# A change to a kernel

A Trainium2 kernel in raw Bass. Each change is traced through the code before it is run; then its result is given, and at the end why.

## The inputs

From the reference program:

~~~python
kernel_name = 'mk_seq_postln_d1_jaxref_r8_f9eae1'
_drawn_inputs = setup_inputs
def setup_inputs(seed: int=0):
    np.random.seed(seed)
    _w = jnp.asarray
    def _L0_attn_setup():
        import jax, jax.numpy as jnp
        import numpy as np
        import math
        B, S, HID = (2, 500, 128)
        H, W, STRIDE = (16, 64, 32)
        D = HID // H
        key = jax.random.key(seed)
        ks = jax.random.split(key, 10)
        std = 0.02
        inp = {'hidden_states': jax.random.normal(ks[0], (B, S, HID), dtype=jnp.float32), 'Wq': jax.random.normal(ks[1], (HID, HID), dtype=jnp.float32) * std, 'bq': jnp.zeros((HID,), dtype=jnp.float32), 'Wk': jax.random.normal(ks[2], (HID, HID), dtype=jnp.float32) * std, 'bk': jnp.zeros((HID,), dtype=jnp.float32), 'Wv': jax.random.normal(ks[3], (HID, HID), dtype=jnp.float32) * std, 'bv': jnp.zeros((HID,), dtype=jnp.float32), 'Wo': jax.random.normal(ks[4], (HID, HID), dtype=jnp.float32) * std, 'bo': jnp.zeros((HID,), dtype=jnp.float32), 'pos_bias': jax.random.normal(ks[5], (H, W, W), dtype=jnp.float32) * std}
        return inp
    _L0_attn_in = _L0_attn_setup()
    def _L0_ffn_setup():
        import jax, jax.numpy as jnp
        import numpy as np
        TOP_K = 2
        key = jax.random.key(seed)
        k0, k1, k2, k3, k4 = jax.random.split(key, 5)
        B, S, D, H, E = (4, 256, 128, 256, 8)
        x = jax.random.normal(k0, (B, S, D), dtype=jnp.float32)
        router_w = jax.random.normal(k1, (E, D), dtype=jnp.float32) * D ** (-0.5)
        w_gate = jax.random.normal(k2, (E, D, H), dtype=jnp.float32) * D ** (-0.5)
        w_up = jax.random.normal(k3, (E, D, H), dtype=jnp.float32) * D ** (-0.5)
        w_down = jax.random.normal(k4, (E, H, D), dtype=jnp.float32) * H ** (-0.5)
        return {'x': x, 'router_w': router_w, 'w_gate': w_gate, 'w_up': w_up, 'w_down': w_down}
    _L0_ffn_in = _L0_ffn_setup()
    _d = {'L0_attn_hidden_states': _L0_attn_in['hidden_states'], 'L0_attn_Wq': _L0_attn_in['Wq'], 'L0_attn_bq': _L0_attn_in['bq'], 'L0_attn_Wk': _L0_attn_in['Wk'], 'L0_attn_bk': _L0_attn_in['bk'], 'L0_attn_Wv': _L0_attn_in['Wv'], 'L0_attn_bv': _L0_attn_in['bv'], 'L0_attn_Wo': _L0_attn_in['Wo'], 'L0_attn_bo': _L0_attn_in['bo'], 'L0_attn_pos_bias': _L0_attn_in['pos_bias'], 'L0_ffn_router_w': _L0_ffn_in['router_w'], 'L0_ffn_w_gate': _L0_ffn_in['w_gate'], 'L0_ffn_w_up': _L0_ffn_in['w_up'], 'L0_ffn_w_down': _L0_ffn_in['w_down']}
    _x0 = _d['L0_attn_hidden_states']
    _d['L0_attn_hidden_states'] = jax.random.normal(jax.random.fold_in(jax.random.key(seed), 1), (32, 256, 128), dtype=_x0.dtype)
    del _x0
    return _d
def setup_inputs(seed=0):
    import zlib
    import numpy as np
    out = dict(_drawn_inputs(seed))
    spreads = {'L0_attn_bq': (0.0, 0.8),
     'L0_attn_bk': (0.0, 2.0),
     'L0_attn_bv': (0.0, 0.1),
     'L0_attn_bo': (0.0, 0.1)}
    factors = {'L0_attn_Wq': 7.716, 'L0_attn_Wk': 7.525, 'L0_attn_pos_bias': 26.638}
    for name, (base, spread) in spreads.items():
        noise = np.random.default_rng([zlib.crc32(name.encode()), seed]).standard_normal(out[name].shape)
        drawn = base * np.exp(spread * noise) if base else spread * noise
        out[name] = jnp.asarray(drawn.astype(out[name].dtype))
    for name, factor in factors.items():
        out[name] = (out[name] * factor).astype(out[name].dtype)
    return out
~~~

## The kernel

This version passes the check below. Parts that the changes do not touch are left out, as marked.

~~~python
from contextlib import ExitStack
import math
import concourse.bass as bass
from concourse import mybir
F32 = mybir.dt.float32
F32R = mybir.dt.float32r
F16 = mybir.dt.float16
BF16 = mybir.dt.bfloat16
U32 = mybir.dt.uint32
I32 = mybir.dt.int32
ALU = mybir.AluOpType
ACT = mybir.ActivationFunctionType
AX_X = mybir.AxisListType.X
P = 128
B, S, DM = 32, 256, 128
# ... lines 16 to 21 left out
STEPS = B // 2
TOK = 2 * S
TT = TOK // P
CHUNKS = B * S // TOK
HALF = 256
HT = HALF // P
N_TOK = B * S
TOP = 2
ROW = DM + 2
PARTS = N_TOK // HALF
REGION = N_TOK + HALF
FULL = TOP * N_TOK // HALF
SPARE = E - 1
SLOT_CHUNKS = FULL + SPARE
KNOWN = STEPS - 4
# ... lines 37 to 46 left out
UNITS = [(0, 64), (128, 192), (256, 320), (384, 448), (32, 96), (288, 352), (160, 416)]
NU = len(UNITS)
# ... lines 49 to 55 left out
def build(nc, x, wq, bq, wk, bk, wv, bv, wo, bo, bias, bias_t, rw_t, wg, wu, wd, out):
    scratch = nc.dram_tensor("scratch", (2, 2, 4, C, D * G, TOK), F16, kind="Internal").ap()
    slots = nc.dram_tensor("slots", (E * REGION + SPARE * HALF, ROW), F32, kind="Internal").ap()
    results = nc.dram_tensor("results", (TOP * N_TOK + (E + SPARE) * HALF, DM), F32, kind="Internal").ap()
    results_steps = results[0:TOP * N_TOK, :].rearrange("(i p t c) d -> i p (t c d)", t=TT, p=P, c=TOP)
    x_steps = x.rearrange("b s d -> (b s) d").rearrange("(i t p) d -> i p t d", t=TT, p=P)
    out_steps = out.rearrange("b s d -> (b s) d").rearrange("(i p t) d -> i p (t d)", t=TT, p=P)
    with ExitStack() as ctx:
        def sb(name, shape, dt=F32):
            return ctx.enter_context(nc.sbuf_tensor(name, shape, dt))
        def sem(name):
            return ctx.enter_context(nc.semaphore(name))
        bank = [ctx.enter_context(nc.psum_tensor(f"bank{i}", [P, 512], F32)) for i in range(2)]
# ... lines 69 to 72 left out
        ident = sb("ident", [P, P])
# ... lines 74 to 81 left out
        bias_hl = sb("bias_hl", [P, 2, 1024], F16)
        wgu_sb = sb("wgu_sb", [P, E, 2, 2 * HID])
        wd_sb = sb("wd_sb", [P, E, 2, P])
# ... lines 85 to 92 stand in the diff
        attention = ExitStack()
        def sb(name, shape, dt=F32):
            return attention.enter_context(nc.sbuf_tensor(name, shape, dt))
        x_sb = sb("x_sb", [P, 2, TT, P])
        xb_sb = sb("xb_sb", [P, 2, TT, P])
        xt_sb = sb("xt_sb", [P, 2, TOK])
        qk_f = sb("qk_f", [P, 2, TOK])
        qk_hl = sb("qk_hl", [P, 2, 2, TOK], F16)
        v_sb = sb("v_sb", [P, 2, NU, H, 2, D + 1])
        neg_max = sb("neg_max", [P, 2, NU, H])
        maxt_sb = sb("maxt_sb", [NU * H, P], BF16)
        max_rows = sb("max_rows", [P, NU * H, 64], BF16)
# ... lines 105 to 107 left out
        ctxt_sb = sb("ctxt_sb", [P, TOK])
        res = sb("res", [P, TT, P])
        stats = sb("stats", [P, TT, 6])
        mean_var = sb("mean_var", [P, TT, 2])
        ve = sb("ve", [P, TT])
        rstd = sb("rstd", [P, TT])
        tri = sb("tri", [P, P], BF16)
        ones = sb("ones", [P, P], BF16)
        euler = sb("euler", [P, TOP * TT])
        x1t_sb = sb("x1t_sb", [P, TOK])
        logit, top = sb("logit", [P, TT, E]), sb("top", [P, TT, E])
        top_at = sb("top_at", [P, TT, E], U32)
        top_f = sb("top_f", [P, TT, TOP])
        neg_top, expo, expo1 = (sb(n, [P, TOP * TT]) for n in ("neg_top", "expo", "expo1"))
        gate2 = sb("gate2", [P, TT, TOP])
# ... lines 123 to 127 left out
        slot_f = sb("slot_f", [P, TOP * TT])
        def reuse(tile, taken_up, *shape):
            n = math.prod(shape)
            part = tile[:, taken_up[0]:taken_up[0] + n]
            taken_up[0] += n
            return part.rearrange("p (a b) -> p a b", b=shape[1]) if len(shape) == 2 else part
        products_in = ExitStack()
        blocks = products_in.enter_context(nc.sbuf_tensor("blocks", [P, 2, 2, G, 4, TOK], F16))
        stack = products_in.enter_context(nc.sbuf_tensor("stack", [P, 2, 2, G, TOK], F16))
        final_y = blocks[:, 1, :, :, :, :].rearrange("p n g j t -> p (n g j t)").bitcast(F32).rearrange(
            "p (n t c d) -> p n t c d", t=TT, c=TOP, d=DM)
# ... lines 139 to 141 left out
        xin = sb("xin", [P, XBUF, HT, ROW])
        sb("to_blocks_1", [P, 992])
        h_sb = sb("h_sb", [P, HBUF, 2, HALF])
        scaled_sb = sb("scaled_sb", [P, RBUF, HT, DM])
        silu_sb = sb("silu_sb", [P, 2, 2 * HALF])
        fill = sb("fill", [P, E, HT, ROW])
# ... lines 148 to 155 left out
        past = reuse(hl_free, wide, FIRST, E)
        jumps = reuse(xt_free, turned, FIRST, E)
        first_f, expert_k = (reuse(xt_free, turned, FIRST) for _ in range(2))
# ... lines 159 to 165 stand in the diff
        made = sem("made")
        first_constants = sem("first_constants")
        constants = sem("constants")
# ... lines 169 to 185 left out
        st_ready, exp_done, pv_done = sem("st_ready"), sem("exp_done"), sem("pv_done")
# ... lines 187 to 189 left out
        ve_done, rstd_done, x1_done = sem("ve_done"), sem("rstd_done"), sem("x1_done")
# ... lines 191 to 205 left out
        def after(eng, semaphore, count):
            if not isinstance(count, int) or count > 0:
                eng.wait_ge(semaphore, count)
        def settle(eng):
            eng.nop(nofuse=True)
        def there(k):
            return not isinstance(k, int) or k < STEPS
# ... lines 213 to 226 stand in the diff
            return bank[1 if s < 2 * HT * HBUF or s % 2 else 0][:, 0:HALF]
        with nc.Block() as block:
            @block.sync
            def _(sp):
                def load(k, par):
# ... lines 232 to 235 left out
                    sp.dma_start(x_sb[:, par, :, :], x_steps[k]).then_inc(x_in, 16)
# ... lines 237 to 245 left out
                sp.dma_start(b_o[:, :], bo.rearrange("(a d) -> a d", a=1).to_broadcast([P, DM])).then_inc(consts_in, 16)
# ... lines 247 to 250 left out
                def halves_out(k, par):
# ... lines 252 to 255 left out
                    for n in range(2):
                        sp.wait_ge(halves, 4 * k + 2 * n + 2)
                        settle(sp)
                        for c in range(C):
                            part = c % 2 if n == 0 else c // 2
                            sp.dma_start(scratch[par, n, :, c, :, :].rearrange("j r t -> r j t"),
                                         qk_hl[:, n, part, :]).then_inc(scratched, 16)
# ... lines 263 to 320 left out
                def spare_fills():
                    sp.wait_ge(fill_made, 2)
                    settle(sp)
                    for n in range(SPARE):
                        at = E * REGION + n * HALF
                        sp.dma_start(slots[at:at + HALF, :].rearrange("(p t) c -> p t c", p=P),
                                     fill[:, n, :, :]).then_inc(filled, 16)
                def expert_fills():
# ... lines 329 to 331 left out
                    for e in range(E):
                        at = sp.value_load(fill_at[0:1, e:e + 1], min_val=REGION * e, max_val=REGION * e + N_TOK)
                        sp.dma_start(slots[bass.ds(at, HALF), :].rearrange("(p t) c -> p t c", p=P),
                                     fill[:, e, :, :]).then_inc(filled, 16)
                def slots_in(s):
                    after(sp, scaled, s + 1 - XBUF)
                    settle(sp)
                    at = table_value(sp, first_at, s, E * REGION + (SPARE - 1) * HALF)
# ... lines 340 to 351 stand in the diff
                        spare_fills()
                    if s == 30:
# ... lines 354 to 361 left out
            def _(pool):
                count = [0]
                def link(ins):
                    count[0] += 1
                    ins.then_inc(made, 1)
                    pool.wait_ge(made, count[0])
                link(pool.memset(ident[:, :], 0.0))
                link(pool.affine_select(out=ident[:, :], in_=ident[:, :], compare_op=ALU.not_equal, fill=1.0, base=0,
                                        pattern=[[-1, P]], channel_multiplier=1))
                pool.memset(minus_half[:, :], -0.5).then_inc(ident_made, 1)
                link(pool.memset(fold_f[:, :], 0.0))
                for base in (0, 64, -64):
                    link(pool.affine_select(out=fold_f[:, :], in_=fold_f[:, :], compare_op=ALU.not_equal, fill=1.0,
                                            base=base, pattern=[[-1, P]], channel_multiplier=1))
                link(pool.tensor_copy(fold[:, :], fold_f[:, :]))
                link(pool.memset(half[:, :], 1.0))
                link(pool.affine_select(out=half[:, :], in_=half[:, :], compare_op=ALU.is_ge, fill=0.0, base=0,
                                        pattern=[[1, P]], channel_multiplier=-64))
                pool.affine_select(out=half[:, :], in_=half[:, :], compare_op=ALU.is_ge, fill=0.0, base=63,
                                   pattern=[[-1, P]], channel_multiplier=64).then_inc(first_constants, 1)
                pool.wait_ge(first_constants, 1)
                def add_bias(k, par):
# ... lines 384 to 386 left out
                    pool.tensor_tensor(xb_sb[:, par, :, :], x_sb[:, par, :, :],
                                       b_o[:, :].unsqueeze(1).to_broadcast([P, TT, P]), ALU.add).then_inc(xb_ready, 1)
                def split(k):
                    after(pool, scratched, 16 * 2 * C * k)
                    for n in range(2):
# ... lines 392 to 395 left out
                        pool.tensor_tensor(qk_hl[:, n, 1, :], qk_f[:, n, :], qk_hl[:, n, 0, :], ALU.subtract).then_inc(halves, 1)
                def deviation(k):
                    pool.wait_ge(mv_done, k + 1)
                    settle(pool)
                    pool.tensor_scalar(ve[:, :], mean_var[:, :, 1], EPS, None, ALU.add).then_inc(ve_done, 1)
# ... lines 401 to 403 left out
                    pool.tensor_tensor(rstd[:, :], ve[:, :], minus_half[:, :], ALU.pow).then_inc(rstd_done, 1)
# ... lines 405 to 408 left out
                def table_constants():
                    pool.wait_ge(halves, 4 * STEPS)
                    settle(pool)
                    pool.iota(region, pattern=[[REGION, E]], base=0, channel_multiplier=0,
                              allow_small_or_imprecise_dtypes=True).then_inc(table_at, 1)
                    pool.iota(marks, pattern=[[0, E], [HALF, PARTS]], base=HALF, channel_multiplier=0,
                              allow_small_or_imprecise_dtypes=True).then_inc(table_at, 1)
                    pool.iota(upto, pattern=[[1, E], [-1, E]], base=0, channel_multiplier=0,
                              allow_small_or_imprecise_dtypes=True).then_inc(table_at, 1)
                    pool.iota(number, pattern=[[1, FIRST], [0, E]], base=0, channel_multiplier=0,
                              allow_small_or_imprecise_dtypes=True).then_inc(table_at, 1)
                def make_fill():
                    pool.wait_ge(st_ready, NU * (STEPS - 1))
# ... lines 422 to 424 left out
                    pool.iota(fill[:, :, :, DM + 1], pattern=[[HALF, E], [1, HT]], base=TOP * N_TOK + E * HALF,
                              channel_multiplier=HT, allow_small_or_imprecise_dtypes=True).then_inc(fill_made, 1)
                def results_out(s):
                    pool.wait_ge(scaled, s + 1)
                    settle(pool)
# ... lines 430 to 453 stand in the diff
                        link(pool.memset(v_sb[64 * a:64 * a + 64, par, :, :, a, D:D + 1], 1.0))
                pool.memset(euler[:, :], EULER).then_inc(v_cleared, 1)
# ... lines 456 to 459 left out
                link(pool.iota(lane[:, :], pattern=[[1, E]], base=0, channel_multiplier=0,
                               allow_small_or_imprecise_dtypes=True))
                link(pool.iota(counts[:, 1, :], pattern=[[REGION, E]], base=0, channel_multiplier=0,
                               allow_small_or_imprecise_dtypes=True))
# ... lines 464 to 472 stand in the diff
                for n, shares in enumerate(SHARES):
                    for q in range(4):
                        link(pool.tensor_scalar(diag[32 * q:32 * q + 32, q // 2, n, :], fold_f[32 * q:32 * q + 32, 0:64],
                                                shares[q % 2], None, ALU.mult))
# ... lines 477 to 479 left out
                deviation(STEPS - 1)
                for s in range(SLOT_CHUNKS):
                    results_out(s)
# ... lines 483 to 489 stand in the diff
                for n, w in enumerate((w_q, w_k)):
                    act.copy(w[:, :].rearrange("p (r j) -> p r j", j=4),
# ... lines 492 to 494 left out
                def xt_copy(k, par):
                    act.wait_ge(xt_ps, k + 1)
                    after(act, v_ps, 2 * (k - 1))
                    act.copy(xt_sb[:, par, :], bank[1][:, :]).then_inc(xt_ready, 1)
                def qk_copy(k):
                    for n, (b, s) in enumerate(((b_qs, SCALE), (b_k, 1.0))):
                        act.wait_ge(qk_ps, 2 * k + n + 1)
                        after(act, halves, 4 * k - 2 + 2 * n)
                        act.activation(qk_f[:, n, :], bank[n][:, :], ACT.Identity, bias=b[:, :], scale=s).then_inc(qk_copied, 1)
                def v_copy(k, par, n):
                    u0, u1 = ((0, 4), (4, NU))[n]
                    act.wait_ge(v_ps, 2 * k + n + 1)
                    after(act, pv_done, NU * (k - 1))
                    for a in range(2):
                        rows = slice(64 * a, 64 * a + 64)
                        last = act.copy(v_sb[rows, par, u0:u1, :, a, 0:D],
                                        bank[n][rows, 0:(u1 - u0) * P].rearrange("p (u h d) -> p u h d", h=H, d=D))
                    last.then_inc(v_copied, 1)
# ... lines 513 to 524 stand in the diff
                    act.activation(ctxt_sb[:, :], ctx_ps[:, :], ACT.Identity, bias=b_v[:, :], scale=1.0).then_inc(ctxt_ready, 1)
                def step(i, par, first, last):
                    if not first:
                        ctx_copy(i - 1)
                    for u in range(NU):
                        act.wait_ge(st_ready, NU * i + u + 1)
                        after(act, pv_done, NU * i + u - 1)
                        act.activation(prob[:, (par + u) % 2, :], scoret_ps[:, :, :].rearrange("p b c -> p (b c)"),
                                       ACT.Exp).then_inc(exp_done, 1)
                        if u == 0 and there(i + 2):
                            xt_copy(i + 2, par)
                        if u == 1 and there(i + 2):
                            qk_copy(i + 2)
                        if u == 2 and there(i + 1):
                            v_copy(i + 1, 1 - par, 0)
                        if u == 3 and not first:
                            x1_copy(i - 1, 1 - par)
                        if u == 5 and 4 <= i < 4 + E:
                            weights_high(i - 4)
                        if u == 5 and last:
# ... lines 545 to 552 stand in the diff
                    if e == 0:
                        act.wait_ge(w_in, 48)
                    act.copy(wgu_sb[:, e, 0, :].bitcast(F32R), wgu_sb[:, e, 1, :]).then_inc(w_high, 1)
                def expert_of(s):
                    return table_value(act, expert_at, s, E - 1)
                def weights_in(s, e):
                    after(act, up_ps, s + 1 - WBUF)
                    settle(act)
                    act.copy(w_slot[:, s % WBUF, :, :], wgu_sb[:, e, :, :]).then_inc(w_ready, 1)
                def high(s):
# ... lines 563 to 565 left out
                    act.copy(x_hi[:, s % HBUF, :], turned_ps(s)).then_inc(x_high, 1)
# ... lines 567 to 579 left out
                ctx_copy(STEPS - 1)
                high(1)
                weights_in(1, expert_of(1))
                for s in range(SLOT_CHUNKS):
# ... lines 584 to 587 left out
                    silu(s)
                    if s + 2 < SLOT_CHUNKS:
                        high(s + 2)
# ... lines 591 to 598 stand in the diff
                    dve.memset(blocks[:, par, :, :, :, :].rearrange("p n g j t -> p (n g j t)").bitcast(F32),
                               0.0).then_inc(cleared, 1)
                dve.wait_ge(bias_in, 64)
                dve.tensor_copy(bias_hl[:, :, :], prob[:, :, :]).then_inc(dve_made, 1)
                dve.wait_ge(dve_made, 1)
                dve.tensor_tensor(bias_hl[64:128, :, :], prob[64:128, :, :], bias_hl[64:128, :, :],
                                  ALU.subtract).then_inc(dve_made, 1)
                dve.memset(max_rows[:, :, :], 0.0).then_inc(rows_cleared, 1)
                def maximum(k, par, v, ps=score_ps):
                    dve.wait_ge(s_ready, NU * k + v + 1)
                    dve.tensor_reduce(neg_max[:, par, v, :], ps[:, :, :].rearrange("p b (h k) -> p (b h) k", k=W),
                                      AX_X, ALU.max, negate=True).then_inc(max_done, 1)
                def max_copy(k):
                    dve.wait_ge(maxt_ps, k + 1)
                    after(dve, rows_in, 32 * k)
                    dve.tensor_copy(maxt_sb[:, :], bank[0][0:NU * H, 0:P]).then_inc(maxt_ready, 1)
                def normalise(i, par, u):
                    n = NU * i + u
                    dve.wait_ge(pv_done, n + 1)
# ... lines 618 to 621 left out
                    dve.tensor_tensor(o_sb[:, (par + u) % 2, :, :, :].rearrange("p a h d -> p h a d"), o[:, :, :, 0:D],
                                      recip[:, :, :].unsqueeze(3).to_broadcast([P, 8, 2, D]), ALU.mult).then_inc(norm_done, 1)
                def residual(k, par):
                    dve.wait_ge(wo_ps, k + 1)
                    dve.wait_ge(xb_ready, k + 1)
                    after(dve, x1_done, k)
                    dve.tensor_tensor(res[:, :, :], bank[0][:, :].rearrange("p (t d) -> p t d", t=TT), xb_sb[:, par, :, :],
                                      ALU.add).then_inc(res_done, 1)
                    dve.wait_ge(res_done, k + 1)
                    for t in range(TT):
                        last = dve.bn_stats(stats[:, t, :], res[:, t, :])
                    last.then_inc(stats_done, 1)
                    dve.wait_ge(stats_done, k + 1)
                    settle(dve)
                    for t in range(TT):
                        last = dve.bn_aggr(mean_var[:, t, :], stats[:, t, :])
# ... lines 638 to 660 stand in the diff
                    settle(dve)
                def top_two(k):
                    dve.wait_ge(logit_ps, k + 1)
                    settle(dve)
                    link(dve.tensor_copy(logit[:, :, :], bank[1 if there(k + 1) else 0][:, 0:TT * E].rearrange("p (t e) -> p t e", t=TT)), k, 1)
                    for t in range(TT):
                        last = dve.max(top[:, t, :], logit[:, t, :])
                    link(last, k, 2)
                    dve.tensor_scalar(neg_top[:, :].rearrange("p (t c) -> p t c", t=TT), top[:, :, 0:TOP], -1.0, None,
                                      ALU.mult).then_inc(neg_done, 1)
                    for t in range(TT):
                        last = dve.max_index(top_at[:, t, :], top[:, t, :], logit[:, t, :])
                    link(last, k, 3)
                    link(dve.tensor_copy(top_f[:, :, :], top_at[:, :, 0:TOP]), k, 4)
                    for c in range(TOP):
                        last = dve.tensor_tensor(pick[:, c, :, :], lane[:, :].unsqueeze(1).to_broadcast([P, TT, E]),
                                                 top_f[:, :, c:c + 1].to_broadcast([P, TT, E]), ALU.is_equal)
                    link(last, k, 5)
                    link(dve.tensor_tensor(member[:, 0:TT, :], pick[:, 0, :, :], pick[:, 1, :, :], ALU.add), k, 6)
                def gates(k):
                    dve.wait_ge(expo_done, k + 1)
                    settle(dve)
                    link(dve.tensor_scalar(expo1[:, :], expo[:, :], 1.0, None, ALU.add), k, 7)
                    link(dve.reciprocal(gate2[:, :, :].rearrange("p t c -> p (t c)"), expo1[:, :]), k, 8)
# ... lines 685 to 699 stand in the diff
                    settle(dve)
                    ranks = bank[0][:, 256:256 + (TT + 1) * E].rearrange("p (t e) -> p t e", t=TT + 1)
                    dve.tensor_tensor(slot_of[:, :, :], ranks[:, 0:TT, :],
                                      counts[:, 1 - par, :].unsqueeze(1).to_broadcast([P, TT, E]), ALU.add)
                    link(dve.tensor_tensor(counts[:, par, :], ranks[:, TT, :], counts[:, 1 - par, :], ALU.add), k, 12)
                    for c in range(TOP):
                        last = dve.tensor_tensor(picked[:, c, :, :], pick[:, c, :, :], slot_of[:, :, :], ALU.mult)
# ... lines 707 to 713 stand in the diff
                            if u < NU:
                                maximum(i + 1, 1 - par, u)
                            if u == NU:
                                max_copy(i + 1)
                        if u == 0 and not first:
                            residual(i - 1, 1 - par)
# ... lines 720 to 729 stand in the diff
                            count_known(par)
                        if u == 1 and last:
                            place_known_a()
                        if u == 3 and last:
                            place_known_b()
                        if u == 5 and not first:
                            gates(i - 1)
                        if u == 4 and not first:
                            top_two(i - 1)
                        if u == (6 if last else 8) and not first:
                            places(i - 1, 1 - par)
                def weights_low(e):
                    dve.wait_ge(w_high, e + 1)
                    settle(dve)
                    dve.tensor_tensor(wgu_sb[:, e, 1, :], wgu_sb[:, e, 1, :], wgu_sb[:, e, 0, :],
                                      ALU.subtract).then_inc(w_low, 1)
# ... lines 746 to 750 left out
                def count_known(par):
                    dve.wait_ge(table_at, 4)
                    dve.wait_ge(scratched, 16 * 2 * C * STEPS)
                    dve.wait_ge(v_ps, 2 * (STEPS - 1))
                    settle(dve)
                    tied(dve.tensor_tensor(taken, counts[:, par, :], region, ALU.subtract))
# ... lines 757 to 765 left out
                def place_known_b():
# ... lines 767 to 769 left out
                    dve.scalar_tensor_tensor(out=first_at[:, 0:FIRST], in0=number[:, :, 0], scalar=float(HALF), in1=first_f,
                                             op0=ALU.mult, op1=ALU.add).then_inc(tables, 1)
# ... lines 772 to 776 left out
                def fill_experts():
                    dve.wait_ge(filled, 16 * SPARE)
                    settle(dve)
                    dve.tensor_scalar(fill[:, :, :, DM + 1], fill[:, :, :, DM + 1], -float(E * HALF), None,
                                      ALU.add).then_inc(fill_made, 1)
# ... lines 782 to 812 left out
                def place_last():
                    tied(dve.tensor_tensor(at_f, at_f, used, ALU.mult))
                    tied(dve.tensor_tensor(spare_of, spare_at, unused, ALU.mult))
                    dve.tensor_tensor(first_at[:, FIRST:SLOT_CHUNKS], at_f, spare_of, ALU.add).then_inc(tables, 1)
                def low(s):
# ... lines 818 to 820 left out
                    dve.tensor_tensor(x_lo[:, s % HBUF, :], turned_ps(s), x_hi[:, s % HBUF, :].bitcast(F32),
                                      ALU.subtract).then_inc(x_low, 1)
                def hidden(s):
# ... lines 824 to 826 left out
                    dve.tensor_tensor(h_sb[:, s % HBUF, :, :].rearrange("p c t -> p (c t)"), silu_sb[:, s % 2, :],
                                      (score_ps, scoret_ps)[s % 2][:, 1, :], ALU.mult).then_inc(h_done, 1)
                def scale(s):
# ... lines 830 to 833 left out
                    dve.tensor_copy(result_at[s % RBUF][:, :], xin[:, s % XBUF, :, DM + 1])
                    for t in range(HT):
                        last = dve.scalar_tensor_tensor(out=scaled_sb[:, s % RBUF, t, :], in0=y[:, t * P:(t + 1) * P],
                                                        scalar=xin[:, s % XBUF, t, DM:DM + 1], in1=xin[:, s % XBUF, t, 0:DM],
                                                        op0=ALU.mult, op1=ALU.add)
                    last.then_inc(scaled, 1)
                for v in range(NU):
# ... lines 841 to 845 left out
                for s in range(SLOT_CHUNKS):
                    if s >= LATE:
                        scale(s - LATE)
                    hidden(s)
                    if s + 2 < SLOT_CHUNKS:
                        low(s + 2)
# ... lines 852 to 858 stand in the diff
                        gates(STEPS - 1)
                    if s == 11:
                        places(STEPS - 1, 1)
                    if s == 13:
                        count_rest((STEPS - 1) % 2)
# ... lines 864 to 884 left out
            def _(pe):
                pe.wait_ge(ident_made, 1)
                def turn_x(k, par):
# ... lines 888 to 890 left out
                    for t in range(TT):
                        last = pe.transpose(bank[1][:, t * P:(t + 1) * P], x_sb[:, par, t, :], ident[:, :])
                    last.then_inc(xt_ps, 1)
                def project_qk(k, par):
# ... lines 895 to 897 left out
                    for n, w in enumerate((w_q, w_k)):
                        pe.matmul(bank[n][:, :], w[:, :], xt_sb[:, par, :], start=True, stop=True).then_inc(qk_ps, 1)
                def turn_x1(k, par):
                    pe.wait_ge(x1_done, k + 1)
                    if there(k + 3):
                        pe.wait_ge(qk_copied, 2 * (k + 4))
# ... lines 904 to 911 stand in the diff
                    for t in range(TT):
                        last = pe.matmul(bank[1 if there(k + 1) else 0][:, t * E:(t + 1) * E], x1t_sb[:, t * P:(t + 1) * P], rw_sb[:, :],
                                         start=True, stop=True)
                    last.then_inc(logit_ps, 1)
                def ranks(k):
                    pe.wait_ge(chain, LINKS * k + 6)
                    pe.wait_ge(res_done, k + 1)
                    if there(k + 2):
# ... lines 920 to 922 left out
                    pe.matmul(bank[0][:, 256:256 + width], tri[:, :], m, start=True, stop=False, skip_group_check=True)
                    for b in range(1, TT + 1):
                        last = pe.matmul(bank[0][:, 256 + b * E:256 + width], ones[:, :], m[:, 0:width - b * E],
                                         start=False, stop=True, skip_group_check=True)
                    last.then_inc(rank_ps, 1)
                def project_v(k, par, n):
                    if n == 1 and not (isinstance(k, int) and k < 2):
                        pe.wait_ge(chain, LINKS * (k - 2) + 1)
                    if isinstance(k, int) and k == STEPS - 1:
# ... lines 932 to 986 left out
                def values(i, par, u):
# ... lines 988 to 999 left out
                    last.then_inc(pv_done, 1)
                def context(i, par, u):
                    pe.wait_ge(norm_done, NU * i + u + 1)
# ... lines 1003 to 1023 left out
                def turn_maxima(k, par):
                    pe.wait_ge(max_done, NU * (k + 1))
                    pe.wait_ge(v_copied, 2 * k + 1)
                    pe.transpose(bank[0][0:NU * H, 0:P], neg_max[:, par, :, :].rearrange("p u h -> p (u h)"),
                                 ident[:, :]).then_inc(maxt_ps, 1)
# ... lines 1029 to 1068 left out
                def turn(s):
# ... lines 1070 to 1072 left out
                    elif s == 2 * HT * HBUF:
                        pe.wait_ge(chain, LINKS * (STEPS - 1) + 12)
# ... lines 1075 to 1141 left out
        def sb(name, shape, dt=F32):
            return ctx.enter_context(nc.sbuf_tensor(name, shape, dt))
# ... lines 1144 to 1147 left out
        with nc.Block() as block:
# ... lines 1149 to 1160 left out
            def _(pool):
                for k in range(CHUNKS):
                    pool.wait_ge(mv2_done, k + 1)
                    after(pool, rstd2_done, k)
                    pool.tensor_scalar(ve2[:, :], mv2[:, k % 4, :, 1], float(TOP * TOP) * EPS, None, ALU.add).then_inc(ve2_done, 1)
# ... lines 1166 to 1178 left out
            def _(dve):
                def choices(k):
                    dve.wait_ge(final_in[k % AHEAD], 16 * (k // AHEAD + 1))
                    after(dve, y_done, k - 3)
                    dve.tensor_tensor(total_sb[:, k % 4, :, :], final_y[:, k % AHEAD, :, 0, :], final_y[:, k % AHEAD, :, 1, :],
                                      ALU.add).then_inc(sum_done, 1)
                def shift(k):
                    dve.wait_ge(rstd2_done, k + 1)
                    after(dve, y_done, k - 3)
                    dve.scalar_tensor_tensor(out=shift2[:, k % 4, :], in0=mv2[:, k % 4, :, 0], scalar=-1.0,
                                             in1=rstd2[:, k % 4, :], op0=ALU.mult, op1=ALU.mult).then_inc(shift2_done, 1)
# ... lines 1190 to 1236 left out
~~~

## The check

Each version is built for the chip and then run in the instruction-level simulator with its race detector on. The run must end, and the outputs must be finite and agree with the reference within bounds. A version can fail by a data race, a semaphore race, a deadlock, NaN or inf, wrong values, a read of memory that it has not written, or a refusal by the build. The simulator fills memory that was never written with NaN and refuses most reads of bytes that still belong to an earlier tile.

## Change 1, to the kernel above

~~~diff
--- before.py
+++ after.py
@@ -85,8 +85,8 @@
         rw_sb = sb("rw_sb", [P, E])
         lane = sb("lane", [P, E])
         counts = sb("counts", [P, 2, E])
-        rows_sb = sb("rows_sb", [P, TOP, TT, ROW])
-        slot_at = sb("slot_at", [P, TOP * TT], U32)
+        rows_sb = sb("rows_sb", [P, 2, TOP, TT, ROW])
+        slot_at = sb("slot_at", [P, 2, TOP * TT], U32)
         fill_at = sb("fill_at", [P, E], I32)
         result_at = [sb(f"result_at{n}", [P, HT], U32) for n in range(RBUF)]
         expert_at, first_at = sb("expert_at", [P, SLOT_CHUNKS], I32), sb("first_at", [P, SLOT_CHUNKS], I32)
@@ -159,7 +159,7 @@
         expert_f, expert_of, used, unused, spare_at, spare_of, at_f = (reuse(hl_free, wide, REST) for _ in range(7))
         x1t_ps, x1t_ready, rows_made = sem("x1t_ps"), sem("x1t_ready"), sem("rows_made")
         logit_ps, chain, neg_done, expo_done = sem("logit_ps"), sem("chain"), sem("neg_done"), sem("expo_done")
-        rank_ps, scattered = sem("rank_ps"), sem("scattered")
+        rank_ps, scattered = sem("rank_ps"), [sem(f"scattered{n}") for n in range(2)]
         qk_in, consts_in = sem("qk_in"), sem("consts_in")
         ident_made, v_cleared = sem("ident_made"), sem("v_cleared")
         bias_in = sem("bias_in")
@@ -213,14 +213,14 @@
         def all_steps(eng, step):
             for i in range(STEPS):
                 step(i, i % 2, i == 0, i == STEPS - 1)
-        def scatter(k, part=range(TOP * TT)):
+        def routed(k):
             nc.gpsimd.wait_ge(chain, LINKS * (k + 1))
             settle(nc.gpsimd)
             nc.gpsimd.wait_ge(rows_made, k + 1)
             settle(nc.gpsimd)
-            for n in part:
-                nc.gpsimd.indirect_dma_start(slots, bass.IndirectOffsetOnAxis(ap=slot_at[:, n:n + 1], axis=0),
-                                             rows_sb[:, n // TT, n % TT, :], None).then_inc(scattered, 16)
+        def scatter(k, n):
+            nc.gpsimd.indirect_dma_start(slots, bass.IndirectOffsetOnAxis(ap=slot_at[:, k % 2, n:n + 1], axis=0),
+                                         rows_sb[:, k % 2, n // TT, n % TT, :], None).then_inc(scattered[k % 2], 16)
         def table_value(eng, table, s, largest):
             return eng.value_load(table[0:1, s:s + 1], min_val=0, max_val=largest)
         def turned_ps(s):
@@ -340,12 +340,13 @@
                     sp.dma_start(xin[:, s % XBUF, :, :],
                                  slots[bass.ds(at, HALF), :].rearrange("(p t) c -> p t c", p=P)).then_inc(load_in[s % XBUF], 16)
                 sp.wait_ge(st_ready, NU * (STEPS - 1))
-                sp.wait_ge(scattered, 16 * TOP * TT * (KNOWN + 1))
+                sp.wait_ge(rows_made, KNOWN + 3)
                 sp.wait_ge(tables, 1)
                 for s in range(SLOT_CHUNKS):
                     if s == FIRST:
                         sp.wait_ge(filled, 16 * (SPARE + E))
-                        sp.wait_ge(scattered, 16 * TOP * TT * STEPS)
+                        for n in range(2):
+                            sp.wait_ge(scattered[n], 16 * TOP * TT * STEPS // 2)
                         sp.wait_ge(tables, 2)
                     slots_in(s)
                     if s == XBUF:
@@ -430,24 +431,44 @@
                     for t in range(HT):
                         pool.indirect_dma_start(results, bass.IndirectOffsetOnAxis(ap=result_at[s % RBUF][:, t:t + 1], axis=0),
                                                 scaled_sb[:, s % RBUF, t, :], None).then_inc(result_out[s % RBUF], 16)
+                def behind(i, u):
+                    pool.wait_ge(pv_done, NU * i + u + 1)
+                    settle(pool)
                 def step(i, par, first, last):
                     if not first:
                         deviation(i - 1)
                     if there(i + 2):
                         split(i + 2)
+                    if i >= 2:
+                        routed(i - 2)
+                        behind(i, 1)
+                        scatter(i - 2, 0)
                     if there(i + 1):
                         add_bias(i + 1, 1 - par)
+                    if i >= 2:
+                        scatter(i - 2, 1)
+                        for u in range(2, 4):
+                            behind(i, u)
+                            scatter(i - 2, u)
                     if last:
-                        scatter(i - 2, range(TT, TOP * TT))
+                        scatter(i - 2, 4)
+                        scatter(i - 2, 5)
                         make_fill()
                     if not first:
                         powers(i - 1)
                     if i == STEPS - 3:
                         table_constants()
-                    if i == STEPS - 2:
-                        scatter(i - 1, range(0, TT))
-                    elif not first:
-                        scatter(i - 1)
+                    if last:
+                        scatter(i - 2, 6)
+                        scatter(i - 2, 7)
+                        routed(i - 1)
+                        for n in range(TOP * TT):
+                            scatter(i - 1, n)
+                    elif i >= 2:
+                        for u in range(4, NU):
+                            behind(i, u)
+                            scatter(i - 2, u)
+                        scatter(i - 2, NU)
                 link(pool.memset(v_sb[:, :, :, :, :, :], 0.0))
                 for a in range(2):
                     for par in range(2):
@@ -464,9 +485,9 @@
                 link(pool.memset(ones[:, :], 1.0))
                 link(pool.affine_select(out=tri[:, :], in_=ones[:, :], compare_op=ALU.is_gt, fill=0.0, base=0,
                                         pattern=[[1, P]], channel_multiplier=-1))
-                for c in range(TOP):
-                    for q in range(TT):
-                        link(pool.iota(rows_sb[:, c, q, DM + 1:DM + 2], pattern=[[0, 1]], base=TOP * P * q + c,
+                for par in range(2):
+                    for c in range(TOP):
+                        link(pool.iota(rows_sb[:, par, c, :, DM + 1], pattern=[[TOP * P, TT]], base=TOP * TOK * par + c,
                                        channel_multiplier=TOP, allow_small_or_imprecise_dtypes=True))
                 split(1)
                 link(pool.memset(diag[:, :, :, :], 0.0))
@@ -483,7 +504,9 @@
                     if s == 4:
                         powers(STEPS - 1)
                     if 14 <= s < 14 + 2 * TOP * TT and s % 2 == 0:
-                        scatter(STEPS - 1, range((s - 14) // 2, (s - 14) // 2 + 1))
+                        if s == 14:
+                            routed(STEPS - 1)
+                        scatter(STEPS - 1, (s - 14) // 2)
             @block.scalar
             def _(act):
                 act.wait_ge(qk_in, 16 * N_QK)
@@ -513,12 +536,6 @@
                 def x1_copy(k, par):
                     act.wait_ge(x1t_ps, k + 1)
                     act.copy(x1t_sb[:, :], bank[1 if there(k + 1) else 0][:, :]).then_inc(x1t_ready, 1)
-                def last_rows(k, par):
-                    after(act, scattered, 16 * TOP * TT * k)
-                    settle(act)
-                    for c in range(TOP):
-                        last = act.copy(rows_sb[:, c, :, 0:DM], x_sb[:, par, :, :])
-                    last.then_inc(rows_made, 1)
                 def ctx_copy(k):
                     act.wait_ge(ctx_done, NU * (k + 1))
                     after(act, wo_ps, k)
@@ -545,8 +562,6 @@
                             act.wait_ge(w_low, E)
                             act.wait_ge(tables, 1)
                             weights_in(0, expert_of(0))
-                        if u == 6 and last:
-                            last_rows(i - 1, 1 - par)
                     if there(i + 1):
                         v_copy(i + 1, 1 - par, 1)
                 def weights_high(e):
@@ -591,8 +606,6 @@
                         weights_in(s + 2, e)
                     if s == 5:
                         x1_copy(STEPS - 1, 1)
-                    if s == 12:
-                        last_rows(STEPS - 1, 1)
             @block.vector
             def _(dve):
                 for par in range(2):
@@ -638,23 +651,16 @@
                     last.then_inc(mv_done, 1)
                 def norm(k):
                     dve.wait_ge(rstd_done, k + 1)
-                    after(dve, scattered, 16 * TOP * TT * k)
+                    after(dve, scattered[k % 2], 16 * TOP * TT * (k // 2))
                     settle(dve)
-                    after(dve, x1t_ps, k)
+                    after(dve, x1t_ps, k - 1)
                     settle(dve)
                     for t in range(TT):
-                        last = dve.tensor_scalar(rows_sb[:, 0, t, 0:DM], res[:, t, :], mean_var[:, t, 0:1], rstd[:, t:t + 1],
-                                                 ALU.subtract, ALU.mult)
+                        last = dve.tensor_scalar(rows_sb[:, k % 2, 0, t, 0:DM], res[:, t, :], mean_var[:, t, 0:1],
+                                                 rstd[:, t:t + 1], ALU.subtract, ALU.mult)
                     last.then_inc(x1_done, 1)
                     dve.wait_ge(x1_done, k + 1)
-                    dve.tensor_copy(rows_sb[:, 1, :, 0:DM], rows_sb[:, 0, :, 0:DM]).then_inc(rows_made, 1)
-                def last_norm(k, par):
-                    dve.wait_ge(rstd_done, k + 1)
-                    settle(dve)
-                    for t in range(TT):
-                        last = dve.tensor_scalar(x_sb[:, par, t, :], res[:, t, :], mean_var[:, t, 0:1], rstd[:, t:t + 1],
-                                                 ALU.subtract, ALU.mult)
-                    last.then_inc(x1_done, 1)
+                    dve.tensor_copy(rows_sb[:, k % 2, 1, :, 0:DM], rows_sb[:, k % 2, 0, :, 0:DM]).then_inc(rows_made, 1)
                 def link(ins, k, n):
                     ins.then_inc(chain, 1)
                     dve.wait_ge(chain, LINKS * k + n)
@@ -685,15 +691,15 @@
                     link(dve.scalar_tensor_tensor(out=gsum[:, :], in0=gate2[:, :, 0], scalar=1e-10, in1=gate2[:, :, 1],
                                                   op0=ALU.add, op1=ALU.add), k, 9)
                     link(dve.reciprocal(ginv[:, :], gsum[:, :]), k, 10)
-                    after(dve, scattered, 16 * TOP * TT * k)
+                    after(dve, scattered[k % 2], 16 * TOP * TT * (k // 2))
                     settle(dve)
-                    last = dve.scalar_tensor_tensor(out=rows_sb[:, :, :, DM], in0=gate2[:, :, :].rearrange("p t c -> p c t"),
-                                                    scalar=float(TOP),
+                    last = dve.scalar_tensor_tensor(out=rows_sb[:, k % 2, :, :, DM],
+                                                    in0=gate2[:, :, :].rearrange("p t c -> p c t"), scalar=float(TOP),
                                                     in1=ginv[:, :].unsqueeze(1).to_broadcast([P, TOP, TT]),
                                                     op0=ALU.mult, op1=ALU.mult)
-                    if not (isinstance(k, int) and k == 0):
-                        last = dve.tensor_scalar(rows_sb[:, :, :, DM + 1], rows_sb[:, :, :, DM + 1], float(TOP * TOK), None,
-                                                 ALU.add)
+                    if k >= 2:
+                        last = dve.tensor_scalar(rows_sb[:, k % 2, :, :, DM + 1], rows_sb[:, k % 2, :, :, DM + 1],
+                                                 float(2 * TOP * TOK), None, ALU.add)
                     link(last, k, 11)
                 def places(k, par):
                     dve.wait_ge(rank_ps, k + 1)
@@ -707,7 +713,7 @@
                     link(last, k, 13)
                     link(dve.tensor_reduce(slot_f[:, :], picked[:, :, :, :].rearrange("p c t e -> p (c t) e"), AX_X, ALU.add),
                          k, 14)
-                    link(dve.tensor_copy(slot_at[:, :], slot_f[:, :]), k, 15)
+                    link(dve.tensor_copy(slot_at[:, k % 2, :], slot_f[:, :]), k, 15)
                 def step(i, par, first, last):
                     for u in range(TURNS):
                         if there(i + 1):
@@ -720,10 +726,7 @@
                         if 1 <= u <= NU:
                             normalise(i, par, u - 1)
                         if u == 2 and not first:
-                            if last:
-                                last_norm(i - 1, 1 - par)
-                            else:
-                                norm(i - 1)
+                            norm(i - 1)
                         if u == 6 and 4 <= i < 4 + E:
                             weights_low(i - 4)
                         if u == 6 and i == STEPS - 2:
@@ -852,7 +855,7 @@
                     if s == 1:
                         residual(STEPS - 1, 1)
                     if s == 4:
-                        last_norm(STEPS - 1, 1)
+                        norm(STEPS - 1)
                     if s == 7:
                         top_two(STEPS - 1)
                     if s == 10:
@@ -904,8 +907,8 @@
                     else:
                         pe.wait_ge(v_copied, min(2 * (k + 2), 2 * STEPS))
                     for t in range(TT):
-                        x1 = rows_sb[:, 0, t, 0:DM] if there(k + 2) else x_sb[:, par, t, :]
-                        last = pe.transpose(bank[1 if there(k + 1) else 0][:, t * P:(t + 1) * P], x1, ident[:, :])
+                        last = pe.transpose(bank[1 if there(k + 1) else 0][:, t * P:(t + 1) * P],
+                                            rows_sb[:, k % 2, 0, t, 0:DM], ident[:, :])
                     last.then_inc(x1t_ps, 1)
                 def logits(k):
                     pe.wait_ge(x1t_ready, k + 1)
~~~

### Trace

1. Hunks in order.
 - `rows_sb` and `slot_at` gain a leading dimension of 2.
 - `scattered` becomes two semaphores.
 - `scatter(k, part)` becomes `routed(k)` (waits) and `scatter(k, n)` (one indirect DMA on parity `k % 2`).
 - SP replaces its first `scattered` wait by `rows_made >= KNOWN + 3`; at `s == FIRST` it waits on both semaphores.
 - The Pool step now scatters block `i - 2`, spaced by `behind` waits on `pv_done`; the last step scatters 13 and 14.
 - The `iota` of the row numbers covers two parities.
 - The Pool tail calls `routed(15)` once at s = 14.
 - ACT loses `last_rows` and its two calls.
 - DVE `norm` uses the parity buffer with waits one block looser; `last_norm` goes.
 - `gates` and `places` use the parity, and row numbers step by `2 * TOP * TOK`.
 - PE `turn_x1` always reads `rows_sb[:, k % 2, 0, t, 0:DM]`.

2. Constants: STEPS = 16, TOK = 512, TT = 4, TOP = 2, KNOWN = 12. One block makes 8 scatters, 128 counts. The links end at 15, and `chain` is waited as `LINKS * (k + 1)`.

3. Growth is 2·4·130·4 = 4160 bytes for `rows_sb` and 32 for `slot_at` per partition. Allocation lines are left out, so no total can be formed. The later tiles, `to_blocks_1` included, are allocated after both, so this growth does not enter their spacing from one another.

4. Row numbers. Old block k: base `256*q + c + 2p` plus 1024k. New parity 0 starts at `256*q + c + 2p`, parity 1 at 1024 more, through `pattern=[[TOP * P, TT]], base=TOP * TOK * par + c`. Blocks 0 and 1 use these as they are; `if k >= 2` adds 2048. Block 2 gives 2048, block 3 gives 3072, block 15 gives 1024 + 7·2048 = 15360. The largest number is 16383, exact in fp32. The `iota` output is a strided [P, 4] view and the pattern has four elements, so the shapes match. These writes are linked on Pool; the first DVE touch of that column is `gates(2)`, whose wait on `scattered[0]` follows Pool's own later scatters. Values are right.

5. Does anything overwrite `rows_sb` too soon? `norm(k)` waits `scattered[k % 2]` for `128 * (k // 2)`. For k = 2 that is 128, all of block 0; for k = 9, 512, blocks 1, 3, 5, 7; for k = 15, 896, blocks 1 to 13. PE is another reader: `after(dve, x1t_ps, k - 1)` means `turn_x1(k - 2)` is complete, the last transpose from that buffer. For k = 0 and 1 both waits vanish and no previous reader exists. The overwrite is ordered.

6. `slot_at[:, k % 2, :]` is written at link 15 by `places(k)`, which follows `gates(k)` on DVE, and `gates(k)` holds the same scatter wait. The gate and number columns are written behind it too. `routed(k)` waits chain `15(k+1)` and `rows_made >= k + 1`, which cover slot numbers, gates and both row copies.

7. Can a `scattered` wait be met by different increments? The Trainium skill's DMA page warns that two in-flight DMAs sharing one semaphore can fill each other's count. Each wait here asks for every increment issued so far on that semaphore: block k cannot be scattered before `rows_made` reaches k + 1, and `norm(k)` increments it only behind its own wait. The gates wait is likewise for blocks before k, and scatter k needs link 15, later than gates. Both complete counts are exact.

8. SP now reads slots after `rows_made >= 15`. The old count was 128·13, blocks 0 to 12. Count 15 is made by `norm(14)`, which waited `scattered[0] >= 896`: blocks 0, 2, ..., 12. Before it DVE ran `norm(13)`, which waited `scattered[1] >= 768`: blocks 1, 3, ..., 11. All 13 blocks are covered through DVE. At `s == FIRST` each semaphore must reach 16·8·16 // 2 = 1024, eight blocks each, by precedence `((16*8)*16)//2`. Correct.

9. With `last_rows` gone, who raises `rows_made` to 15 and 16? `norm(14)` in DVE step 15 at u = 2 and `norm(15)` at s = 4 do, through `tensor_copy(...).then_inc(rows_made, 1)`. No printed line still reads x1 from `x_sb`; `turn_x1` was changed with it. The copy reads what `tensor_scalar` wrote only after `dve.wait_ge(x1_done, k + 1)`.

10. Are all scatters issued once? Step i from 2 to 14: n = 0, 1, 2, 3, then 4, 5, 6 in `range(4, NU)` and 7 by `scatter(i - 2, NU)`; NU = 7. That covers blocks 0 to 12. Step 15: block 13 as 0; 1; 2, 3; 4, 5; 6, 7, and block 14 as 0 to 7. The tail covers s = 14, 16, ..., 28, block 15 as 0 to 7. Complete.

11. Waits across steps. `routed(i - 2)` in step i needs `places(i - 2)`, run in DVE step i - 1 at u = 8. `norm(i - 1)` in DVE step i needs scatter(i - 3), finished in Pool step i - 1 behind `pv_done >= 7i`. In step 15, `routed(14)` needs chain 225, from `places(14)` at u = 6, which needs `gates(14)` and blocks 0 to 12 only. `norm(15)` and `gates(15)` need block 13, issued earlier on Pool. `routed(15)` waits for `places(15)` at s = 11; by then Pool has issued `results_out` up to s = 14, whose `scaled` counts DVE reaches independently. No cycle among these.

12. The tight place is inside a step. Pool runs `behind(i, 2)` and `behind(i, 3)` before `powers(i - 1)`, and DVE stops in turn 5 at `dve.wait_ge(expo_done, k + 1)`. So unit 3's values (`pv_done >= 7i + 4`) must finish before DVE passes `gates(i - 1)` in turn 5. For i = 2, that is `pv_done >= 18`.

13. What has DVE done by then? In turn 2, `maximum(i + 1, 1 - par, 2)` and `normalise(i, par, 1)` come before `norm`. The parities `(par + u) % 2` put units 1 and 3 in the same slot, so values(3) could reuse a slot that normalise(1) has emptied, if the output has two slots as `o_sb` does. ACT's exp(3) needs `pv_done >= 7i + 2`, values(1), and precedes `x1_copy` in the u = 3 turn. `v_copy(i + 1, 0)` at u = 2 needs only the first half of `project_v`, not the chain-gated second. ACT therefore reaches exp(3) without turn 3 of DVE.

14. PE remains. A cycle arises if PE issues something that needs DVE's `gates(i - 1)` ahead of values(i, 3). The PE step order is in left-out lines. `turn_x1` must lie before values(4), since ACT's exp(4) follows `x1_copy`; whether it precedes values(3) is not visible. The waits for units 4 to 6 come after `powers`. The printed lines show no closed cycle.

15. Pool `behind(i, 1)` before `add_bias(i + 1)` needs values(1), which DVE turn 2 requires anyway. Last-step `make_fill` stays before `powers(14)`, and its printed wait is `st_ready >= 105`, met before step 15's units finish.

16. Buffers, numbering, counts and the SP handover all hold. The riskiest new access is SP's read of `slots`, closed by `norm(14)` waiting `scattered[0] >= 896` behind `norm(13)`'s 768. The remaining danger is a hang at step 2 through `behind(i, 3)` and PE's unseen order, ranked above a space refusal. A pass is the more likely result.

Verdict before the run: it passes the check (chance of passing: 69 in 100).

### Result

The version passed the check. It also gave the right result on a Trainium2 chip.

## Why change 1 passed

A near version failed with a semaphore race:

~~~text
SemaphoreRace: DVE (I-6625) waits for semaphore $108 scattered >= 128, which can be met by Pool (I-2281) (incremented it to 16), Pool (I-2288) (incremented it to 32), Pool (I-2293) (incremented it to 48), Pool (I-2298) (incremented it to 64), Pool (I-2306) (incremented it to 80), Pool (I-2311) (incremented it to 96), Pool (I-2316) (incremented it to 112), Pool (I-2319) (incremented it to 128) and also by Pool (I-2293) (incremented it to 48), Pool (I-2298) (incremented it to 64), Pool (I-2306) (incremented it to 80), Pool (I-2311) (incremented it to 96), Pool (I-2316) (incremented it to 112), Pool (I-2319) (incremented it to 128), Pool (I-2346) (incremented it to 144), Pool (I-2353) (incremen [cut]
~~~

From that version to this one:

~~~diff
--- before.py
+++ after.py
@@ -160,5 +160,5 @@
         x1t_ps, x1t_ready, rows_made = sem("x1t_ps"), sem("x1t_ready"), sem("rows_made")
         logit_ps, chain, neg_done, expo_done = sem("logit_ps"), sem("chain"), sem("neg_done"), sem("expo_done")
-        rank_ps, scattered = sem("rank_ps"), sem("scattered")
+        rank_ps, scattered = sem("rank_ps"), [sem(f"scattered{n}") for n in range(2)]
         qk_in, consts_in = sem("qk_in"), sem("consts_in")
         ident_made, v_cleared = sem("ident_made"), sem("v_cleared")
@@ -221,5 +221,5 @@
         def scatter(k, n):
             nc.gpsimd.indirect_dma_start(slots, bass.IndirectOffsetOnAxis(ap=slot_at[:, k % 2, n:n + 1], axis=0),
-                                         rows_sb[:, k % 2, n // TT, n % TT, :], None).then_inc(scattered, 16)
+                                         rows_sb[:, k % 2, n // TT, n % TT, :], None).then_inc(scattered[k % 2], 16)
         def table_value(eng, table, s, largest):
             return eng.value_load(table[0:1, s:s + 1], min_val=0, max_val=largest)
@@ -341,10 +341,11 @@
                                  slots[bass.ds(at, HALF), :].rearrange("(p t) c -> p t c", p=P)).then_inc(load_in[s % XBUF], 16)
                 sp.wait_ge(st_ready, NU * (STEPS - 1))
-                sp.wait_ge(scattered, 16 * TOP * TT * (KNOWN + 1))
+                sp.wait_ge(rows_made, KNOWN + 3)
                 sp.wait_ge(tables, 1)
                 for s in range(SLOT_CHUNKS):
                     if s == FIRST:
                         sp.wait_ge(filled, 16 * (SPARE + E))
-                        sp.wait_ge(scattered, 16 * TOP * TT * STEPS)
+                        for n in range(2):
+                            sp.wait_ge(scattered[n], 16 * TOP * TT * STEPS // 2)
                         sp.wait_ge(tables, 2)
                     slots_in(s)
@@ -651,5 +652,5 @@
                 def norm(k):
                     dve.wait_ge(rstd_done, k + 1)
-                    after(dve, scattered, 16 * TOP * TT * (k - 1))
+                    after(dve, scattered[k % 2], 16 * TOP * TT * (k // 2))
                     settle(dve)
                     after(dve, x1t_ps, k - 1)
@@ -691,5 +692,5 @@
                                                   op0=ALU.add, op1=ALU.add), k, 9)
                     link(dve.reciprocal(ginv[:, :], gsum[:, :]), k, 10)
-                    after(dve, scattered, 16 * TOP * TT * (k - 1))
+                    after(dve, scattered[k % 2], 16 * TOP * TT * (k // 2))
                     settle(dve)
                     last = dve.scalar_tensor_tensor(out=rows_sb[:, k % 2, :, :, DM],
~~~

The place most easily broken is the reuse of `rows_sb` and `slot_at` while the scatters of two blocks are in flight. `norm(k)` overwrites parity `k % 2` and needs block k - 2 and earlier to have landed, but block k - 1 may still be in flight. With one semaphore, `after(dve, scattered, 16 * TOP * TT * (k - 1))` asks 128 at k = 2. Block 1's scatters can be issued by then, so increments of block 1 can fill in for late ones of block 0.

The near version's message shows this: `scattered >= 128` can be met by the eight Pool increments I-2281 to I-2319, and also by a set that omits I-2281 and I-2288 and takes I-2346 (to 144) and I-2353.

In this version `.then_inc(scattered[k % 2], 16)` counts each parity apart, and `after(dve, scattered[k % 2], 16 * TOP * TT * (k // 2))` asks for every increment issued on it: 128 at k = 2, 896 at k = 15. Block k raises that semaphore only after `routed(k)`, which needs `rows_made >= k + 1`, made by `norm(k)` behind the same wait.

SP's early wait would have the same fault with one semaphore (not run alone); `rows_made >= 15` replaces it. The rule is the message's, and the DMA page's warning about two DMAs in flight sharing one semaphore agrees.

The trace in hindsight. The forecast was right. Step 7 decided it, with step 5's counts (128, 512, 896) and step 8's handover (896 and 768).

Step 11 holds: `gates(14)` waits for `scattered[0] >= 896`, the even blocks 0 to 12, and the odd blocks 1 to 11 come through `norm(13)`, earlier on DVE, so `places(14)` needs blocks 0 to 12 only and closes no cycle.

Steps 12 to 14 left a hang through `behind(i, 3)` open, resting on PE's left-out order; the pass settles it for the simulator, and the chip run gave the right result. Step 3 formed no space total; the build accepted it.

To carry over. When a buffer that DMAs scatter from is doubled so that two blocks can be in flight, check that each increment on its semaphore that a wait for the older block does not count is ordered after that wait or after the increments it counts; otherwise a partial count on one shared semaphore can be met by the newer block.
